# A change to a kernel

A Trainium2 kernel in raw Bass. Each change is traced through the code before it is run; then its result is given, and at the end why.

## The kernel

This version passes the check below. Parts that the changes do not touch are left out, as marked.

~~~python
from contextlib import ExitStack
import numpy as np
import concourse.bass as bass
from concourse import mybir
P = 128
F32 = mybir.dt.float32
I32 = mybir.dt.int32
U8 = mybir.dt.uint8
BF16 = mybir.dt.bfloat16
F16 = mybir.dt.float16
ALU = mybir.AluOpType
ACT = mybir.ActivationFunctionType
AX_X = mybir.AxisListType.X
EPS = 1e-5
SLOPE = 0.2
FAR = 1e30
BANK = 512
WIN = 42
U = 4
Q4 = 4
MAX_COUNT = 255.0
def build(nc, x, src, dst, edge_weight, W1, b1, Wt, bt, W2, b2, W, a, identity, below, spare, steps, out):
    N, D = x.shape
    E = src.shape[0]
    H = W1.shape[1]
    NT = (N + P - 1) // P
    REST = N - (NT - 1) * P
# ... lines 28 to 33 left out
    NC = -(-(N + WIN) // 4) * 4
    ROWS_IN = 100
    CI = ET // ROWS_IN
    W_ROW = H + 1
# ... lines 38 to 40 left out
    acc_src = [nc.dram_tensor(f"acc_src_{u}", (N + EP, W_ROW), F32, kind="Internal").ap() for u in range(U)]
    acc_dst = nc.dram_tensor("acc_dst", (N + EP, W_ROW), F32, kind="Internal").ap()
# ... lines 43 to 50 left out
    def rows(t):
        return P if t < NT - 1 else REST
    with ExitStack() as ctx:
        def sb(name, shape, dt=F32):
            return ctx.enter_context(nc.sbuf_tensor(name, shape, dt))
        def sem(name):
            return ctx.enter_context(nc.semaphore(name))
        ident = sb("ident", [P, P])
        x_sb = sb("x_sb", [P, NT, D])
        w2_sb = sb("w2_sb", [H, 2 * D])
        b2_row = sb("b2_row", [P, 2 * D])
        w_sb = sb("w_sb", [D, D])
        a_row = sb("a_row", [P, 2 * D])
        stats = sb("stats", [P, NT, 6])
        mean_var = sb("mean_var", [P, NT, 2])
        std = sb("std", [P, NT, 1])
        rstd = sb("rstd", [P, NT, 1])
        until_nodes = ctx.enter_context(ExitStack())
        accT = until_nodes.enter_context(nc.sbuf_tensor("accT", [H, NC], F32, side="right"))
        cnt_row = until_nodes.enter_context(nc.sbuf_tensor("cnt_row", [1, NC], F32, side="right"))
        until_summed = ctx.enter_context(ExitStack())
        edges = until_summed.enter_context(nc.sbuf_tensor("edges", [EP, 6, ET], F32, side="right"))
# ... lines 73 to 76 left out
        psum = [ctx.enter_context(nc.psum_tensor(f"ps{i}", [P, BANK], F32)) for i in range(8)]
# ... lines 78 to 82 left out
        std_ready = sem("std_ready")
        var_ready = sem("var_ready")
        h_ready = sem("h_ready")
# ... lines 86 to 90 left out
        class Chain:
            def __init__(self):
                self.n = 0
            def __call__(self, eng, ins):
                self.n += 1
# ... lines 96 to 102 stand in the diff
            for t in range(NT):
                last = dve.bn_aggr(mean_var[:, t, :], stats[:, t, :])
# ... lines 105 to 117 stand in the diff
            h_sb = esb("h_sb", [P, NT, D])
            w1a = esb("w1a", [D + 1, H])
            w1b = esb("w1b", [D, H])
            hT = esb("hT", [D + 1, NT, P])
            BT = 5
# ... lines 123 to 152 left out
            with nc.Block() as block:
# ... lines 154 to 201 left out
                def _(sp):
# ... lines 203 to 243 left out
                    for b in range(NT // BT):
# ... lines 245 to 250 left out
                        ):
                            lo = b * BT * P
                            whole = BT if b < NT // BT - 1 else BT - 1
                            sp.dma_start(table[lo:lo + whole * P, :].rearrange("(t p) h -> p t h", p=P),
                                         of[:, 0:whole, :]).then_inc(stored[q], 16)
                            n += 1
                            if whole < BT:
                                sp.dma_start(table[lo + whole * P:N, :], of[0:REST, whole, :]).then_inc(stored[q], 16)
                                n += 1
                        assert n == STORES or b == NT // BT - 1
                    last = (NT // BT - 1) % 2
                    for q in range(2):
                        batches = (NT // BT + 1 - q) // 2
                        sp.wait_ge(stored[q], 16 * STORES * (batches + (q == last)))
                @block.gpsimd
                def _(pool):
                    pool.memset(accT[:, :], 0.0).then_inc(zeros_set, 1)
                    pool.memset(cnt_row[:, :], 0.0)
                    pool.memset(cols[:, :, :].rearrange("p t n -> p (t n)").bitcast(I32), 0)
                @block.scalar
                def _(act):
                    act.wait_ge(var_ready, 1)
                    nc.scalar.activation(std[:, :, :], mean_var[:, :, 1:2], ACT.Sqrt).then_inc(std_ready, 1)
# ... lines 274 to 283 left out
                    for acc in acc_src:
                        for k in range(2):
                            act.dma_start(acc.rearrange("(k p c) w -> k p (c w)", k=2, p=EP)[k], accT[0:EP, 0:(N + EP) // EP // 2 * W_ROW])\
                                .then_inc(zeroed, 16)
                            n += 1
                    for k in range(3):
                        act.dma_start(q_parts[k][N:NC, :], accT[0:NC - N, 0:H // 2].bitcast(BF16))\
# ... lines 291 to 293 left out
                    act.wait_ge(zeroed, 16 * n)
                @block.vector
                def _(dve):
                    dve.memset(x_sb[:, NT - 1, :], 0.0).then_inc(tail_set, 1)
# ... lines 298 to 304 stand in the diff
                    dve.wait_ge(w_ready, 1)
                    split(dve, raw[:, 2, :], t_rest[:, :], [t_3[:, k, :] for k in range(3)]).then_inc(w_ready, 1)
                    for t in range(NT):
                        dve.wait_ge(hT_ready, t + 1)
                        dve.tensor_copy(hT[0:D, t, :], psum[t % 2][0:D, 0:P]).then_inc(hT_used, 1)
                        if t >= 1:
                            copy_pq(dve, t - 1)
                    copy_pq(dve, NT - 1)
                    place_edges(dve)
                @block.tensor
                def _(pe):
                    pe.wait_ge(loaded, 160)
                    pe.wait_ge(h_ready, 1)
                    for t in range(NT + 1):
                        if t < NT:
                            if t >= 2:
                                pe.wait_ge(hT_used, t - 1)
                            pe.transpose(psum[t % 2][0:D, 0:P], h_sb[:, t, :], ident[:, :]).then_inc(hT_ready, 1)
# ... lines 323 to 332 left out
                    for k in range(3):
                        for c in range(0, CI, U):
# ... lines 335 to 337 left out
                            for v in range(U):
                                last = pe.transpose(psum[4 + n % 4][0:EP, v * ROWS_IN:(v + 1) * ROWS_IN],
                                                    raw[:, k, (c + v) * EP:(c + v + 1) * EP],
                                                    ident[0:ROWS_IN, 0:ROWS_IN])
                            last.then_inc(turned, 1)
# ... lines 343 to 352 left out
        with ExitStack() as mid:
            def msb(name, shape, dt=F32):
                return mid.enter_context(nc.sbuf_tensor(name, shape, dt))
            def msem(name):
                return mid.enter_context(nc.semaphore(name))
# ... lines 358 to 385 left out
            AT_CNT, AT_MULT = 64, 128
            PER = -(-NT // 3)
            CHUNKS = [(b, min(PER, NT - b)) for b in range(0, NT, PER)]
            NCH = len(CHUNKS)
# ... lines 390 to 416 left out
            own = msem("own")
# ... lines 418 to 423 left out
            with nc.Block() as block:
# ... lines 425 to 493 left out
                    def step(ins, r, q, k):
                        ins.then_inc(own, 1)
                        dve.wait_ge(own, (r * Q4 + q) * OWN + k)
# ... lines 497 to 641 left out
                def _(pe):
# ... lines 643 to 675 left out
                    def count_pairs(r, q, chunks):
                        g, s = r * Q4 + q, q % 2
                        pe.wait_ge(pair_hot_ready, g + 1)
                        for c in chunks:
                            b, n = CHUNKS[c]
                            past(pe, pairs_used, g * NCH + (c - 1))
                            for u in range(U):
                                last = pe.matmul(ps_pair[(NCH * q + c) % 2][:, 0:n * WIN], src_hot[:, s, u, :],
                                                 pair_hot[:, s, u, b * WIN:(b + n) * WIN],
                                                 start=(u == 0), stop=(u == U - 1))
                            last.then_inc(pairs_ready, 1)
                    def sum_rows(r, q):
# ... lines 688 to 702 left out
                        for u in range(U):
                            last = pe.matmul(ps_dst[0:EP, AT_MULT + u:AT_MULT + u + 1], equal_b[:, s, u, :],
                                             ones[:, :], start=True, stop=True)
                        last.then_inc(summed, 1)
# ... lines 707 to 711 left out
                    def work(r):
                        for q in range(Q4):
# ... lines 714 to 717 left out
                            sum_rows(r, q)
                            if exists(r, q + 3):
                                time_part(*after(r, q + 3))
# ... lines 721 to 762 stand in the diff
            return eng.If(eng.value_load(flag_i[0:1, 0:1], min_val=0, max_val=1) == 1)
        with ExitStack() as gen:
            def gsb(name, shape, dt=F32):
                return gen.enter_context(nc.sbuf_tensor(name, shape, dt))
            def gsem(name):
                return gen.enter_context(nc.semaphore(name))
            g_zeros = gsb("g_zeros", [EP, N])
# ... lines 770 to 803 left out
            with nc.Block() as block:
                @block.sync
                def _(sp):
# ... lines 807 to 856 left out
                def _(dve):
                    with if_general(dve):
                        dve.wait_ge(g_loaded, 64)
                        OWN_G = 2 + 3 * U + 2
                        with dve.Fori(0, G) as g:
                            def step(k, ins):
                                ins.then_inc(g_own, 1)
                                dve.wait_ge(g_own, g * OWN_G + k)
# ... lines 865 to 877 left out
                            for u in range(U):
# ... lines 879 to 892 left out
                                if u == 0:
                                    dve.wait_ge(g_fetched, (g + 1) * (2 * U * 16))
                                    dve.wait_ge(g_temb_out, g + 1)
                                    dve.tensor_tensor(g_rows[:, 0, :, :], g_rows[:, 0, :, :], g_rows[:, 1, :, :],
                                                      ALU.add).then_inc(g_half, 1)
                                    dve.wait_ge(g_half, g + 1)
                                    dve.tensor_tensor(g_rows[:, 0, :, :], g_rows[:, 0, :, :], g_temb[:, :, :],
                                                      ALU.add).then_inc(g_pre, 1)
# ... lines 901 to 909 left out
                def _(act):
                    with if_general(act):
                        with act.Fori(0, G) as g:
                            act.wait_ge(g_temb_in, g + 1)
                            nc.scalar.activation(g_temb[:, :, :], g_temb[:, :, :], ACT.Silu).then_inc(g_temb_out, 1)
                            act.wait_ge(g_pre, g + 1)
                            nc.scalar.activation(g_hid[:, :, :], g_rows[:, 0, :, :], ACT.Silu).then_inc(g_hid_ready, 1)
                            act.wait_ge(g_summed, (g + 1) * U)
                            for k in range(2):
                                last = nc.scalar.copy(g_sums[:, k, :, 0:H],
                                                      psum[2 + k][0:EP, :].rearrange("p (u h) -> p u h", u=U))
                            last.then_inc(g_sums_ready, 1)
                @block.tensor
                def _(pe):
                    with if_general(pe):
                        with pe.Fori(0, G) as g:
                            pe.wait_ge(g_keys, g + 1)
                            for k in range(2):
                                for u in range(U):
                                    last = pe.transpose(psum[k][0:EP, u * EP:(u + 1) * EP],
                                                        g_key[:, k, u:u + 1].to_broadcast([EP, EP]),
                                                        ident[0:EP, 0:EP])
                            last.then_inc(g_turned, 1)
                            pe.wait_ge(g_hid_ready, g + 1)
                            for u in range(U):
                                pe.wait_ge(g_equal_ready, g * U + (u + 1))
                                for k in range(2):
                                    last = pe.matmul(psum[2 + k][0:EP, u * H:(u + 1) * H], g_equal[:, k, :],
# ... lines 938 to 1105 stand in the diff
        GROW = 1.0 / SLOPE - 1.0
# ... lines 1107 to 1112 stand in the diff
        src_grown = sb("src_grown", [P, NT])
        total = sb("total", [P, 2, 2])
        far = sb("far", [P, 1])
# ... lines 1116 to 1121 stand in the diff
        cnt_loaded = sem("cnt_loaded")
        relu_ready = sem("relu_ready")
        score_ready = sem("score_ready")
        shift_ready = sem("shift_ready")
# ... lines 1126 to 1137 left out
        CN = [(lo, min(BANK, N - lo)) for lo in range(0, N, BANK)]
        assert len(CN) <= 7
        def tiles_scalar(act, counts, general):
# ... lines 1141 to 1148 left out
            def relu(t):
# ... lines 1150 to 1152 left out
                nc.scalar.activation(weight[0:n, t % QS, :], s2_row[0:n, 0:N], ACT.Relu,
                                     bias=src_grown[0:n, t:t + 1], scale=GROW).then_inc(relu_ready, 1)
# ... lines 1155 to 1170 left out
        def tiles_vector(dve, counts, general):
            def largest(t):
# ... lines 1173 to 1175 left out
                def step(k, ins):
                    ins.then_inc(own_way, 1)
                    dve.wait_ge(own_way, t * OWN_D + k)
# ... lines 1179 to 1181 left out
                step(2, dve.tensor_tensor(z[:, 1:2], z[:, 0:1], from_src[0:n, t:t + 1], ALU.add))
                step(3, dve.scalar_tensor_tensor(z[:, 2:3], z[:, 1:2], SLOPE, z[:, 1:2], ALU.mult, ALU.max))
                dve.scalar_tensor_tensor(shift[0:n, t:t + 1], from_src[0:n, t:t + 1], SLOPE, z[:, 2:3],
                                         ALU.mult, ALU.subtract).then_inc(shift_ready, 1)
            def weigh(t):
                n, q = rows(t), t % 2
# ... lines 1188 to 1191 left out
                own_step(t, 1, dve.scalar_tensor_tensor(w, w, BOUND, counts(t), ALU.min, ALU.mult,
                                                        accum_out=total[0:n, q, 0:1]))
                own_step(t, 2, dve.tensor_scalar(total[0:n, q, 0:1], total[0:n, q, 0:1], 0.5, None, ALU.max))
                own_step(t, 3, dve.reciprocal(total[0:n, q, 1:2], total[0:n, q, 0:1]))
                dve.tensor_scalar(gain[0:n, q, :], hh[0:n, t, :], total[0:n, q, 1:2], None,
                                  ALU.mult).then_inc(gain_ready, 1)
            def own_step(t, k, ins):
                ins.then_inc(own_weigh, 1)
                dve.wait_ge(own_weigh, t * OWN_W + k)
# ... lines 1201 to 1206 stand in the diff
                weigh(t)
                if general and t + 1 < NT:
                    largest(t + 1)
        def from_bytes(t):
            return cols[0:rows(t), t, 0:N]
        def from_dram(t):
            return cnt[0:rows(t), :]
        with nc.Block() as block:
            @block.sync
            def _(sp):
                with if_general(sp):
                    for t in range(NT):
                        n = rows(t)
                        if t >= 1:
                            sp.wait_ge(gain_ready, t)
                        sp.dma_start(cnt[0:n, :],
                                     pairs[t * P * N:(t * P + n) * N, :].rearrange("(p d) o -> p (d o)", p=n))\
                            .then_inc(cnt_loaded, 16)
                    sp.wait_ge(cnt_loaded, 16 * NT)
                full = (NT - 1) * P
                sp.wait_ge(y_ready, NT)
                sp.dma_start(out[0:full, :].rearrange("(t p) d -> p t d", p=P), y[:, 0:NT - 1, :]).then_inc(written, 16)
                sp.dma_start(out[full:N, :], y[0:REST, NT - 1, :]).then_inc(written, 16)
                sp.wait_ge(written, 32)
            @block.gpsimd
            def _(pool):
                for t in range(NT):
                    n = rows(t)
                    pool.wait_ge(relu_ready, t + 1)
                    pool.tensor_tensor(weight[0:n, t % QS, :], weight[0:n, t % QS, :], s2_row[0:n, 0:N],
                                       ALU.add).then_inc(score_ready, 1)
# ... lines 1238 to 1243 stand in the diff
                    tiles_vector(dve, from_bytes, False)
                dve.wait_ge(spread, NT)
                for c, (lo, n) in enumerate(CN):
                    dve.tensor_scalar(low[:, lo:lo + n], psum[c][0:D, 0:n], 0.0, None, ALU.min).then_inc(low_ready, 1)
                for c, (lo, n) in enumerate(CN):
                    dve.wait_ge(exp_ready, c + 1)
                    chain(dve, dve.tensor_scalar(low[:, lo:lo + n], low[:, lo:lo + n], -1.0, None, ALU.add))
                    dve.scalar_tensor_tensor(act_out[:, lo:lo + n], psum[c][0:D, 0:n], 0.0, low[:, lo:lo + n],
                                             ALU.max, ALU.add).then_inc(elu_ready, 1)
                for t in range(NT):
                    n = rows(t)
                    dve.wait_ge(yT_ready, t + 1)
                    dve.tensor_tensor(y[0:n, t, :], psum[t % 2][0:n, 0:D], x1[0:n, t, :], ALU.add)\
# ... lines 1257 to 1263 stand in the diff
                    tiles_scalar(act, from_dram, True)
                with act.Else():
                    tiles_scalar(act, from_bytes, False)
                for c, (lo, n) in enumerate(CN):
                    act.wait_ge(low_ready, c + 1)
# ... lines 1269 to 1274 stand in the diff
                    for c, (lo, m) in enumerate(CN):
                        last = pe.matmul(psum[c][0:D, 0:m], gain[0:n, q, :], weight[0:n, t % QS, lo:lo + m],
                                         start=(t == 0), stop=(t == NT - 1))
                    last.then_inc(spread, 1)
                pe.wait_ge(elu_ready, len(CN))
                for t in range(NT):
                    n = rows(t)
                    if t >= 2:
                        pe.wait_ge(y_ready, t - 1)
                    pe.transpose(psum[t % 2][0:n, 0:D], act_out[:, t * P:t * P + n], ident[0:D, 0:D])\
                        .then_inc(yT_ready, 1)
INPUTS = ["x", "src", "dst", "edge_weight", "L0_gnn_W1", "L0_gnn_b1", "L0_gnn_Wt", "L0_gnn_bt", "L0_gnn_W2",
          "L0_gnn_b2", "L1_gnn_W", "L1_gnn_a"]
def constants(N, E):
    rows = max(k for k in range(1, P + 1) if E % k == 0)
    p = np.arange(rows)
# ... lines 1291 to 1296 left out
def kernel(**inputs):
# ... lines 1298 to 1300 left out
    N, D = arrays["x"].shape
# ... lines 1302 to 1311 left out
~~~

## The check

Each version is built for the chip and then run in the instruction-level simulator with its race detector on. The run must end, and the outputs must be finite and agree with the reference within bounds. A version can fail by a data race, a semaphore race, a deadlock, NaN or inf, wrong values, a read of memory that it has not written, or a refusal by the build. The simulator fills memory that was never written with NaN and refuses most reads of bytes that still belong to an earlier tile. The race detector takes semaphore waits and drains, with what follows from them, as order. Queue order serves between TensorE's matmuls and transposes, except in the row-tile case below; on another engine it does not order a compute instruction's write after an earlier compute instruction's read, whatever the distance. It also counts as data races, when nothing orders them, two engines on one PSUM bank and 32-partition quadrant, reads included; two matmuls from different row tiles of one tiling mode into one bank and quadrant; and two Pool instructions in which different Q7 cores both read or both write the same 16 partitions, the cores being counted from each operand's start partition. A wait on an engine's compute instruction covers its earlier compute instructions. Most reads of SBUF or PSUM bytes last written under another tensor's name are refused, padding included.

## Change 1, to the kernel above

~~~diff
--- before.py
+++ after.py
@@ -96,7 +96,7 @@
                 ins.then_inc(dve_step, 1)
                 eng.wait_ge(dve_step, self.n)
         chain = Chain()
-        def layer_norm(dve, step, rows_in, h_sb, which):
+        def layer_norm(dve, step, rows_in, h_sb):
             for t in range(NT):
                 last = dve.bn_stats(stats[:, t, :], rows_in[:, t, :])
             step(dve, last)
@@ -105,13 +105,12 @@
             step(dve, last)
             dve.tensor_scalar(mean_var[:, :, 1:2], mean_var[:, :, 1:2], EPS, None,
                               ALU.add).then_inc(var_ready, 1)
-            dve.wait_ge(std_ready, 1 + which)
+            dve.wait_ge(std_ready, 1)
             step(dve, dve.reciprocal(rstd[:, :, :], std[:, :, :]))
             step(dve, dve.tensor_tensor(h_sb[:, :, :], rows_in[:, :, :],
                                         mean_var[:, :, 0:1].to_broadcast([P, NT, D]), ALU.subtract))
-            step(dve, dve.tensor_tensor(h_sb[:, :, :], h_sb[:, :, :],
-                                        rstd[:, :, :].to_broadcast([P, NT, D]), ALU.mult))
-            dve.tensor_scalar(h_sb[:, :, :], h_sb[:, :, :], 0.0, None, ALU.max).then_inc(h_ready, 1)
+            dve.scalar_tensor_tensor(h_sb[:, :, :], h_sb[:, :, :], 0.0, rstd[:, :, :].to_broadcast([P, NT, D]),
+                                     ALU.max, ALU.mult).then_inc(h_ready, 1)
         with ExitStack() as early:
             def esb(name, shape, dt=F32):
                 return early.enter_context(nc.sbuf_tensor(name, shape, dt))
@@ -298,7 +297,7 @@
                     dve.memset(hT[D:D + 1, :, :], 1.0)
                     windows(dve)
                     dve.wait_ge(loaded, 160)
-                    layer_norm(dve, chain, x_sb, h_sb, 0)
+                    layer_norm(dve, chain, x_sb, h_sb)
                     dve.wait_ge(w_loaded, 32)
                     split(dve, w_f[:, :, :], t_rest[0:1, 0:2 * H].rearrange("p (a h) -> p a h", a=2),
                           [w_3[:, :, k, :] for k in range(3)]).then_inc(w_ready, 1)
@@ -721,42 +720,206 @@
                             if exists(r, q + 2):
                                 turn(*after(r, q + 2))
                     rounds(pe, work, R)
-        s_sb = sb("s_sb", [P, NT, W_ROW])
-        def load_sums(sp, tables, done):
-            full = (NT - 1) * P
-            for u in range(U):
-                sp.dma_start(tables[:, u, 0:NT - 1, :],
-                             acc_src[u][0:full, :].rearrange("(t p) w -> p t w", p=P)).then_inc(done, 16)
-                sp.dma_start(tables[0:REST, u, NT - 1, :], acc_src[u][full:N, :]).then_inc(done, 16)
-        def join_tables(dve, tables):
-            for u in range(1, U):
-                chain(dve, dve.tensor_tensor(s_sb[:, :, :], (tables[:, 0] if u == 1 else s_sb)[:, :, :],
-                                             tables[:, u, :, :], ALU.add))
+        CT = BANK // P
+        CH = [(t, min(CT, NT - t)) for t in range(0, NT, CT)]
+        x1 = sb("x1", [P, NT, D])
+        h2T = sb("h2T", [D, NT * P])
+        from_src = sb("from_src", [P, NT])
+        s2_row = sb("s2_row", [P, N])
+        cnt_src = sb("cnt_src", [P, NT])
+        class Update:
+            def __init__(self, name, stack, LS):
+                self.LS = LS
+                def usb(what, shape):
+                    return stack.enter_context(nc.sbuf_tensor(f"{what}_{name}", shape, F32))
+                def usem(what):
+                    return stack.enter_context(nc.semaphore(f"{what}_{name}"))
+                self.tables = usb("tables", [P, LS, U, CT, W_ROW])
+                self.sum_src = usb("sum_src", [P, 2, CT, H])
+                self.sT = usb("sT", [H, 2, CT * P])
+                self.normed = usb("normed", [P, 2, CT, D])
+                self.w_srcT = usb("w_srcT", [D, P + 1])
+                self.a_col = usb("a_col", [D, 2])
+                self.a_rep = usb("a_rep", [D, P])
+                self.a_loaded = usem("a_loaded")
+                self.a_ready = usem("a_ready")
+                self.v_in = usem("v_in")
+                self.v_ready = usem("v_ready")
+                self.tables_loaded = [usem(f"tables_loaded_{k}") for k in range(LS)]
+                self.joined = usem("joined")
+                self.sT_in = usem("sT_in")
+                self.sT_ready = usem("sT_ready")
+                self.up_ready = usem("up_ready")
+                self.x1_ready = usem("x1_ready")
+                self.var_ready = usem("var_ready")
+                self.std_ready = usem("std_ready")
+                self.normed_ready = usem("normed_ready")
+                self.h2T_in = usem("h2T_in")
+                self.h2T_ready = usem("h2T_ready")
+                self.s2_in = usem("s2_in")
+                self.s2_ready = usem("s2_ready")
+                self.from_ready = usem("from_ready")
+                self.own = usem("own")
+            def sync(self, sp):
+                LS = self.LS
+                for k in range(2):
+                    sp.dma_start(self.a_col[:, k:k + 1], a[0:1, k * D:(k + 1) * D].rearrange("o d -> d o"),
+                                 allow_slow_non_contiguous=True).then_inc(self.a_loaded, 16)
+                for c, (t, k) in enumerate(CH):
+                    if c >= LS:
+                        sp.wait_ge(self.joined, c - LS + 1)
+                    for u in range(U):
+                        of = acc_src[u][t * P:t * P + k * P, :] if rows(t + k - 1) == P else acc_src[u][t * P:N, :]
+                        n = P if k > 1 else rows(t)
+                        sp.dma_start(self.tables[0:n, c % LS, u, 0:k, :], of.rearrange("(t p) w -> p t w", p=n))\
+                            .then_inc(self.tables_loaded[c % LS], 16)
+            def vector(self, dve):
+                LS = self.LS
+                m = 0
+                def step(ins):
+                    nonlocal m
+                    m += 1
+                    ins.then_inc(self.own, 1)
+                    dve.wait_ge(self.own, m)
+                dve.wait_ge(self.a_loaded, 32)
+                dve.tensor_copy(self.a_rep[:, :], self.a_col[:, 1:2].to_broadcast([D, P])).then_inc(self.a_ready, 1)
+                for c, (t, k) in enumerate(CH):
+                    n = P if k > 1 else rows(t)
+                    tiles = slice(t, t + k)
+                    four = self.tables[0:n, c % LS, :, 0:k, :]
+                    s = self.sum_src[0:n, c % 2, 0:k, :]
+                    dve.wait_ge(self.tables_loaded[c % LS], (c // LS + 1) * U * 16)
+                    if c >= 2:
+                        dve.wait_ge(self.sT_in, c - 1)
+                    step(dve.tensor_tensor(four[:, 0:2], four[:, 0:2], four[:, 2:4], ALU.add))
+                    dve.tensor_tensor(cnt_src[0:n, tiles], four[:, 0, :, H], four[:, 1, :, H], ALU.add)
+                    dve.tensor_tensor(s, four[:, 0, :, 0:H], four[:, 1, :, 0:H], ALU.add).then_inc(self.joined, 1)
+                    dve.wait_ge(self.joined, c + 1)
+                    of = x1[0:n, tiles, :]
+                    step(dve.tensor_tensor(of, b2_row[0:n, 0:D].unsqueeze(1).to_broadcast([n, k, D]),
+                                           cnt_src[0:n, tiles].unsqueeze(2).to_broadcast([n, k, D]), ALU.mult))
+                    step(dve.tensor_tensor(of, of, x_sb[0:n, tiles, :], ALU.add))
+                    dve.wait_ge(self.up_ready, c + 1)
+                    dve.tensor_tensor(of, of, psum[2 + c % 2][0:n, 0:k * D].rearrange("p (t d) -> p t d", t=k),
+                                      ALU.add).then_inc(self.x1_ready, 1)
+                    dve.wait_ge(self.x1_ready, c + 1)
+                    for j in range(t, t + k):
+                        last = dve.bn_stats(stats[0:n, j, :], x1[0:n, j, :])
+                    step(last)
+                    for j in range(t, t + k):
+                        last = dve.bn_aggr(mean_var[0:n, j, :], stats[0:n, j, :])
+                    step(last)
+                    dve.tensor_scalar(mean_var[0:n, tiles, 1:2], mean_var[0:n, tiles, 1:2], EPS, None,
+                                      ALU.add).then_inc(self.var_ready, 1)
+                    h = self.normed[0:n, c % 2, 0:k, :]
+                    if c >= 2:
+                        dve.wait_ge(self.h2T_in, c - 1)
+                    step(dve.tensor_tensor(h, of, mean_var[0:n, tiles, 0:1].to_broadcast([n, k, D]), ALU.subtract))
+                    dve.wait_ge(self.std_ready, c + 1)
+                    step(dve.reciprocal(rstd[0:n, tiles, :], std[0:n, tiles, :]))
+                    dve.scalar_tensor_tensor(h, h, 0.0, rstd[0:n, tiles, :].to_broadcast([n, k, D]),
+                                             ALU.max, ALU.mult).then_inc(self.normed_ready, 1)
+                dve.wait_ge(self.s2_in, len(CH))
+                dve.tensor_copy(from_src[:, 0:NT - 1], psum[7][:, 0:NT - 1])
+                dve.tensor_copy(from_src[0:REST, NT - 1:NT], psum[7][0:REST, NT - 1:NT]).then_inc(self.from_ready, 1)
+            def scalar(self, act):
+                act.wait_ge(self.v_in, 1)
+                nc.scalar.copy(self.w_srcT[:, :], psum[6][0:D, 0:P + 1]).then_inc(self.v_ready, 1)
+                for c in range(len(CH) + 1):
+                    if c < len(CH):
+                        t, k = CH[c]
+                        n = k * P if k > 1 else rows(t)
+                        act.wait_ge(self.sT_in, c + 1)
+                        if c >= 2:
+                            act.wait_ge(self.up_ready, c - 1)
+                        nc.scalar.copy(self.sT[:, c % 2, 0:n], psum[c % 2][:, 0:n]).then_inc(self.sT_ready, 1)
+                    if c >= 1:
+                        t, k = CH[c - 1]
+                        n = k * P if k > 1 else rows(t)
+                        of = slice(t * P, t * P + n)
+                        act.wait_ge(self.h2T_in, c)
+                        nc.scalar.copy(h2T[:, of], psum[4][0:D, 0:n]).then_inc(self.h2T_ready, 1)
+                        act.wait_ge(self.s2_in, c)
+                        nc.scalar.copy(s2_row[:, of], psum[5][:, 0:n]).then_inc(self.s2_ready, 1)
+                    if c < len(CH):
+                        t, k = CH[c]
+                        n = P if k > 1 else rows(t)
+                        act.wait_ge(self.var_ready, c + 1)
+                        nc.scalar.activation(std[0:n, t:t + k, :], mean_var[0:n, t:t + k, 1:2],
+                                             ACT.Sqrt).then_inc(self.std_ready, 1)
+            def tensor(self, pe):
+                pe.wait_ge(self.a_ready, 1)
+                pe.matmul(psum[6][0:D, 0:P], w_sb[:, :], self.a_rep[:, :], start=True, stop=True)
+                pe.matmul(psum[6][0:D, P:P + 1], w_sb[:, :], self.a_col[:, 0:1], start=True, stop=True)\
+                    .then_inc(self.v_in, 1)
+                for c in range(len(CH) + 1):
+                    if c < len(CH):
+                        t, k = CH[c]
+                        pe.wait_ge(self.joined, c + 1)
+                        if c >= 2:
+                            pe.wait_ge(self.sT_ready, c - 1)
+                        for j in range(k):
+                            n = rows(t + j)
+                            last = pe.transpose(psum[c % 2][:, j * P:j * P + n], self.sum_src[0:n, c % 2, j, :],
+                                                ident[0:n, 0:n])
+                        last.then_inc(self.sT_in, 1)
+                        pe.wait_ge(self.sT_ready, c + 1)
+                        if c >= 2:
+                            pe.wait_ge(self.x1_ready, c - 1)
+                        for j in range(k):
+                            n = rows(t + j)
+                            of = slice((t + j) * P, (t + j) * P + n)
+                            to = psum[2 + c % 2][0:n, j * D:(j + 1) * D]
+                            pe.matmul(to, self.sT[:, c % 2, j * P:j * P + n], w2_sb[:, 0:D], start=True, stop=False)
+                            pe.matmul(to, accT[:, of], w2_sb[:, D:2 * D], start=False, stop=False)
+                            last = pe.matmul(to, cnt_row[:, of], b2_row[0:1, D:2 * D], start=False, stop=True)
+                        last.then_inc(self.up_ready, 1)
+                    if c >= 1:
+                        t, k = CH[c - 1]
+                        pe.wait_ge(self.normed_ready, c)
+                        pe.wait_ge(self.v_ready, 1)
+                        if c >= 2:
+                            pe.wait_ge(self.h2T_ready, c - 1)
+                        for j in range(k):
+                            n = rows(t + j)
+                            last = pe.transpose(psum[4][0:D, j * P:j * P + n], self.normed[0:n, (c - 1) % 2, j, :],
+                                                ident[0:n, 0:n])
+                        last.then_inc(self.h2T_in, 1)
+                        pe.wait_ge(self.h2T_ready, c)
+                        if c >= 2:
+                            pe.wait_ge(self.s2_ready, c - 1)
+                        for j in range(k):
+                            n = rows(t + j)
+                            pe.matmul(psum[7][0:n, t + j:t + j + 1], h2T[:, (t + j) * P:(t + j) * P + n],
+                                      self.w_srcT[:, P:P + 1], start=True, stop=True)
+                        n = k * P if k > 1 else rows(t)
+                        pe.matmul(psum[5][:, 0:n], self.w_srcT[:, 0:P], h2T[:, t * P:t * P + n],
+                                  start=True, stop=True).then_inc(self.s2_in, 1)
         with ExitStack() as looking:
-            tables = looking.enter_context(nc.sbuf_tensor("tables", [P, U, NT, W_ROW], F32))
             most = looking.enter_context(nc.sbuf_tensor("most", [P, 1], F32))
-            tail_clear = looking.enter_context(nc.semaphore("tail_clear"))
-            tables_loaded = looking.enter_context(nc.semaphore("tables_loaded"))
             most_ready = looking.enter_context(nc.semaphore("most_ready"))
             most_turned = looking.enter_context(nc.semaphore("most_turned"))
+            update = Update("fast", looking, 3)
             with nc.Block() as block:
                 @block.sync
                 def _(sp):
-                    sp.wait_ge(tail_clear, 1)
-                    load_sums(sp, tables, tables_loaded)
+                    update.sync(sp)
                 @block.vector
                 def _(dve):
-                    dve.memset(tables[:, :, NT - 1, :], 0.0).then_inc(tail_clear, 1)
-                    dve.wait_ge(tables_loaded, 2 * U * 16)
-                    join_tables(dve, tables)
-                    dve.tensor_reduce(most[:, :], s_sb[:, :, H], AX_X, ALU.max).then_inc(most_ready, 1)
+                    chain(dve, dve.memset(cnt_src[:, :], 0.0))
+                    update.vector(dve)
+                    dve.tensor_reduce(most[:, :], cnt_src[:, :], AX_X, ALU.max).then_inc(most_ready, 1)
                     dve.wait_ge(most_turned, 1)
                     chain(dve, dve.tensor_reduce(flag[:, 1:2], psum[0][0:1, 0:P], AX_X, ALU.max))
                     dve.tensor_scalar(flag[:, 2:3], flag[:, 0:1], WIN - 0.5, None, ALU.is_gt)
                     chain(dve, dve.tensor_scalar(flag[:, 3:4], flag[:, 1:2], MAX_COUNT + 0.5, None, ALU.is_gt))
                     chain(dve, dve.tensor_tensor(flag_i[:, :], flag[:, 2:3], flag[:, 3:4], ALU.max))
+                @block.scalar
+                def _(act):
+                    update.scalar(act)
                 @block.tensor
                 def _(pe):
+                    update.tensor(pe)
                     pe.wait_ge(most_ready, 1)
                     pe.transpose(psum[0][0:1, 0:P], most[:, 0:1], ident[:, :]).then_inc(most_turned, 1)
         def if_general(eng):
@@ -938,168 +1101,48 @@
                                                      g_hid[:, u, :], start=True, stop=True)
                                 last.then_inc(g_summed, 1)
         with ExitStack() as turn_back:
-            tables = turn_back.enter_context(nc.sbuf_tensor("tables_2", [P, U, NT, W_ROW], F32))
             by_dst = turn_back.enter_context(nc.sbuf_tensor("by_dst", [P, NT, W_ROW], F32))
-            tail_clear_2 = turn_back.enter_context(nc.semaphore("tail_clear_2"))
-            tables_loaded_2 = turn_back.enter_context(nc.semaphore("tables_loaded_2"))
+            by_dst_loaded = turn_back.enter_context(nc.semaphore("by_dst_loaded"))
             dst_turned = turn_back.enter_context(nc.semaphore("dst_turned"))
-            joined = turn_back.enter_context(nc.semaphore("joined"))
             dst_taken = turn_back.enter_context(nc.semaphore("dst_taken"))
+            again = Update("general", turn_back, 2)
             with nc.Block() as block:
                 @block.sync
                 def _(sp):
                     with if_general(sp):
-                        sp.wait_ge(tail_clear_2, 1)
-                        load_sums(sp, tables, tables_loaded_2)
                         full = (NT - 1) * P
                         sp.dma_start(by_dst[:, 0:NT - 1, :], acc_dst[0:full, :].rearrange("(t p) w -> p t w", p=P))\
-                            .then_inc(tables_loaded_2, 16)
-                        sp.dma_start(by_dst[0:REST, NT - 1, :], acc_dst[full:N, :]).then_inc(tables_loaded_2, 16)
+                            .then_inc(by_dst_loaded, 16)
+                        sp.dma_start(by_dst[0:REST, NT - 1, :], acc_dst[full:N, :]).then_inc(by_dst_loaded, 16)
+                        again.sync(sp)
                 @block.vector
                 def _(dve):
                     with if_general(dve):
-                        dve.memset(by_dst[:, NT - 1, :], 0.0)
-                        dve.memset(tables[:, :, NT - 1, :], 0.0).then_inc(tail_clear_2, 1)
-                        dve.wait_ge(tables_loaded_2, (2 * U + 2) * 16)
-                        for u in range(1, U):
-                            dve.tensor_tensor(s_sb[:, :, :], (tables[:, 0] if u == 1 else s_sb)[:, :, :],
-                                              tables[:, u, :, :], ALU.add).then_inc(joined, 1)
-                            dve.wait_ge(joined, u)
                         for t in range(NT):
                             n = rows(t)
                             dve.wait_ge(dst_turned, t + 1)
                             dve.tensor_copy(accT[:, t * P:t * P + n], psum[t % 2][:, 0:n])
                             dve.tensor_copy(cnt_row[:, t * P:t * P + n], psum[t % 2][0:1, P:P + n])\
                                 .then_inc(dst_taken, 1)
+                        again.vector(dve)
+                @block.scalar
+                def _(act):
+                    with if_general(act):
+                        again.scalar(act)
                 @block.tensor
                 def _(pe):
                     with if_general(pe):
-                        pe.wait_ge(tables_loaded_2, (2 * U + 2) * 16)
+                        pe.wait_ge(by_dst_loaded, 32)
                         for t in range(NT):
+                            n = rows(t)
                             if t >= 2:
                                 pe.wait_ge(dst_taken, t - 1)
-                            pe.transpose(psum[t % 2][:, 0:P], by_dst[:, t, 0:H], ident[:, :])
-                            pe.transpose(psum[t % 2][0:1, P:2 * P], by_dst[:, t, H:H + 1], ident[:, :])\
+                            pe.transpose(psum[t % 2][:, 0:n], by_dst[0:n, t, 0:H], ident[0:n, 0:n])
+                            pe.transpose(psum[t % 2][0:1, P:P + n], by_dst[0:n, t, H:H + 1], ident[0:n, 0:n])\
                                 .then_inc(dst_turned, 1)
+                        pe.wait_ge(dst_taken, NT)
+                        again.tensor(pe)
         until_summed.close()
-        x1 = sb("x1", [P, NT, D])
-        hh = sb("hh", [P, NT, D])
-        from_src = sb("from_src", [P, NT])
-        nodes_summed = sem("nodes_summed")
-        sT_ready = sem("sT_ready")
-        sT_used = sem("sT_used")
-        up_ready = sem("up_ready")
-        up_used = sem("up_used")
-        NP = NT * P
-        CH = [(c, min(BANK, NP - c)) for c in range(0, NP, BANK)]
-        late = ctx.enter_context(ExitStack())
-        s2_row = sb("s2_row", [P, NP])
-        with ExitStack() as back:
-            def bsb(name, shape, dt=F32):
-                return back.enter_context(nc.sbuf_tensor(name, shape, dt))
-            h_sb = bsb("h2_sb", [P, NT, D])
-            sT = bsb("sT", [P, 2, P])
-            h2T = bsb("h2T", [D, NT, P])
-            w_src = bsb("w_src", [D, D + 1])
-            a_col = bsb("a_col", [D, 2])
-            a_rep = bsb("a_rep", [D, P])
-            v_rep = bsb("v_rep", [D, P])
-            col_loaded = sem("col_loaded")
-            rep_ready = sem("rep_ready")
-            wT_ready = sem("wT_ready")
-            wT_used = sem("wT_used")
-            h2T_ready = sem("h2T_ready")
-            h2T_used = sem("h2T_used")
-            hh_ready = sem("hh_ready")
-            hh_used = sem("hh_used")
-            s2_ready = sem("s2_ready")
-            s2_used = sem("s2_used")
-            with nc.Block() as block:
-                @block.sync
-                def _(sp):
-                    for k in range(2):
-                        sp.dma_start(a_col[:, k:k + 1], a[0:1, k * D:(k + 1) * D].rearrange("o d -> d o"),
-                                     allow_slow_non_contiguous=True).then_inc(col_loaded, 16)
-                @block.vector
-                def _(dve):
-                    chain(dve, dve.memset(x1[:, NT - 1, :], 0.0))
-                    for t in range(NT):
-                        n = rows(t)
-                        dve.wait_ge(up_ready, t + 1)
-                        dve.tensor_tensor(x1[0:n, t, :], psum[2 + t % 2][0:n, 0:D], x_sb[0:n, t, :],
-                                          ALU.add).then_inc(up_used, 1)
-                        dve.wait_ge(up_used, t + 1)
-                        last = dve.scalar_tensor_tensor(x1[0:n, t, :], b2_row[0:n, 0:D], s_sb[0:n, t, H:H + 1],
-                                                        x1[0:n, t, :], ALU.mult, ALU.add)
-                    chain(dve, last)
-                    dve.wait_ge(col_loaded, 32)
-                    dve.tensor_copy(a_rep[:, :], a_col[:, 1:2].to_broadcast([D, P])).then_inc(rep_ready, 1)
-                    layer_norm(dve, chain, x1, h_sb, 1)
-                    dve.wait_ge(wT_ready, 1)
-                    dve.tensor_copy(w_src[:, :], psum[4][0:D, 0:D + 1])
-                    dve.tensor_copy(v_rep[:, :], psum[4][0:D, P:2 * P]).then_inc(wT_used, 1)
-                    for t in range(NT):
-                        dve.wait_ge(h2T_ready, t + 1)
-                        dve.tensor_copy(h2T[:, t, :], psum[t % 2][0:D, 0:P]).then_inc(h2T_used, 1)
-                    for t in range(NT):
-                        dve.wait_ge(hh_ready, t + 1)
-                        dve.tensor_copy(hh[:, t, :], psum[2 + t % 2][:, 0:D])
-                        dve.tensor_copy(from_src[:, t:t + 1], psum[2 + t % 2][:, D:D + 1]).then_inc(hh_used, 1)
-                @block.scalar
-                def _(act):
-                    for t in range(NT):
-                        act.wait_ge(sT_ready, t + 1)
-                        if t >= 2:
-                            act.wait_ge(up_ready, t - 1)
-                        nc.scalar.copy(sT[:, t % 2, :], psum[t % 2][:, 0:P]).then_inc(sT_used, 1)
-                    act.wait_ge(var_ready, 2)
-                    nc.scalar.activation(std[:, :, :], mean_var[:, :, 1:2], ACT.Sqrt).then_inc(std_ready, 1)
-                    for c, (lo, n) in enumerate(CH):
-                        act.wait_ge(s2_ready, c + 1)
-                        nc.scalar.copy(s2_row[:, lo:lo + n], psum[6 + c % 2][:, 0:n]).then_inc(s2_used, 1)
-                @block.tensor
-                def _(pe):
-                    for t in range(NT + 1):
-                        if t < NT:
-                            if t >= 2:
-                                pe.wait_ge(sT_used, t - 1)
-                            pe.transpose(psum[t % 2][:, 0:P], s_sb[:, t, 0:H], ident[:, :]).then_inc(sT_ready, 1)
-                        if t >= 1:
-                            u = t - 1
-                            pe.wait_ge(sT_used, u + 1)
-                            if u >= 2:
-                                pe.wait_ge(up_used, u - 1)
-                            n = rows(u)
-                            of = slice(u * P, u * P + n)
-                            pe.matmul(psum[2 + u % 2][0:n, 0:D], sT[:, u % 2, 0:n], w2_sb[:, 0:D],
-                                      start=True, stop=False)
-                            pe.matmul(psum[2 + u % 2][0:n, 0:D], accT[:, of], w2_sb[:, D:2 * D],
-                                      start=False, stop=False)
-                            pe.matmul(psum[2 + u % 2][0:n, 0:D], cnt_row[:, of], b2_row[0:1, D:2 * D],
-                                      start=False, stop=True).then_inc(up_ready, 1)
-                    pe.wait_ge(rep_ready, 1)
-                    pe.transpose(psum[4][0:D, 0:D], w_sb[:, :], ident[0:D, 0:D])
-                    pe.matmul(psum[4][0:D, D:D + 1], w_sb[:, :], a_col[:, 0:1], start=True, stop=True)
-                    pe.matmul(psum[4][0:D, P:2 * P], w_sb[:, :], a_rep[:, :], start=True, stop=True)\
-                        .then_inc(wT_ready, 1)
-                    pe.wait_ge(h_ready, 2)
-                    for t in range(NT):
-                        if t >= 2:
-                            pe.wait_ge(h2T_used, t - 1)
-                        pe.transpose(psum[t % 2][0:D, 0:P], h_sb[:, t, :], ident[:, :]).then_inc(h2T_ready, 1)
-                    pe.wait_ge(wT_used, 1)
-                    pe.wait_ge(h2T_used, NT)
-                    for c, (lo, n) in enumerate(CH):
-                        if c >= 2:
-                            pe.wait_ge(s2_used, c - 1)
-                        pe.matmul(psum[6 + c % 2][:, 0:n], v_rep[:, :],
-                                  h2T[:, :, :].rearrange("d t p -> d (t p)")[:, lo:lo + n], start=True, stop=True)\
-                            .then_inc(s2_ready, 1)
-                    for t in range(NT):
-                        if t >= 2:
-                            pe.wait_ge(hh_used, t - 1)
-                        pe.matmul(psum[2 + t % 2][:, 0:D + 1], h2T[:, t, :], w_src[:, :], start=True, stop=True)\
-                            .then_inc(hh_ready, 1)
         until_nodes.close()
         QS = 4
         PS = 3
@@ -1107,6 +1150,8 @@
         BOUND = 1e30
         weight = sb("weight", [P, QS, N])
         cnt = sb("cnt", [P, N])
+        hh = sb("hh", [P, NT, D])
+        wT = sb("wT", [D, D])
         apart = sb("apart", [P, PS, N], BF16)
         best = sb("best", [P, NT, 3])
         shift = sb("shift", [P, NT])
@@ -1116,6 +1161,11 @@
         gain = sb("gain", [P, 2, D])
         low, act_out = cnt[0:D, :], weight[0:D, 1, :]
         y = weight[:, 0, 0:NT * D].rearrange("p (t d) -> p t d", t=NT)
+        HH = [(t, min(7, NT - t)) for t in range(0, NT, 7)]
+        wT_in = sem("wT_in")
+        wT_ready = sem("wT_ready")
+        hh_in = sem("hh_in")
+        hh_used = sem("hh_used")
         src_ready = sem("src_ready")
         far_set = sem("far_set")
         apart_ready = sem("apart_ready")
@@ -1201,6 +1251,17 @@
             largest(0)
             if not general:
                 largest(1)
+            for b, (t, k) in enumerate(HH):
+                n = rows(t + k - 1)
+                dve.wait_ge(hh_in, b + 1)
+                if n < P and k > 1:
+                    dve.tensor_copy(hh[:, t:t + k - 1, :],
+                                    psum[3 + b][:, 0:(k - 1) * D].rearrange("p (t d) -> p t d", d=D))
+                    dve.tensor_copy(hh[0:n, t + k - 1, :], psum[3 + b][0:n, (k - 1) * D:k * D]).then_inc(hh_used, 1)
+                else:
+                    dve.tensor_copy(hh[0:n, t:t + k, :],
+                                    psum[3 + b][0:n, 0:k * D].rearrange("p (t d) -> p t d", d=D)).then_inc(hh_used, 1)
+            dve.wait_ge(hh_used, len(HH))
             for t in range(NT):
                 if not general and t + 2 < NT:
                     largest(t + 2)
@@ -1238,6 +1299,8 @@
             @block.vector
             def _(dve):
                 dve.memset(far[:, :], FAR).then_inc(far_set, 1)
+                dve.wait_ge(wT_in, 1)
+                dve.tensor_copy(wT[:, :], psum[7][0:D, 0:D]).then_inc(wT_ready, 1)
                 with if_general(dve):
                     tiles_vector(dve, from_dram, True)
                 with dve.Else():
@@ -1257,7 +1320,8 @@
                         .then_inc(y_ready, 1)
             @block.scalar
             def _(act):
-                nc.scalar.mul(src_grown[:, :], from_src[:, :], GROW).then_inc(src_ready, 1)
+                nc.scalar.mul(src_grown[:, 0:NT - 1], from_src[:, 0:NT - 1], GROW)
+                nc.scalar.mul(src_grown[0:REST, NT - 1:NT], from_src[0:REST, NT - 1:NT], GROW).then_inc(src_ready, 1)
                 act.wait_ge(src_ready, 1)
                 act.wait_ge(far_set, 1)
                 with if_general(act):
@@ -1269,6 +1333,15 @@
                     nc.scalar.activation(low[:, lo:lo + n], low[:, lo:lo + n], ACT.Exp).then_inc(exp_ready, 1)
             @block.tensor
             def _(pe):
+                pe.transpose(psum[7][0:D, 0:D], w_sb[:, :], ident[0:D, 0:D]).then_inc(wT_in, 1)
+                pe.wait_ge(wT_ready, 1)
+                for b, (t, k) in enumerate(HH):
+                    for j in range(k):
+                        n = rows(t + j)
+                        last = pe.matmul(psum[3 + b][0:n, j * D:(j + 1) * D], h2T[:, (t + j) * P:(t + j) * P + n],
+                                         wT[:, :], start=True, stop=True)
+                    last.then_inc(hh_in, 1)
+                pe.wait_ge(hh_used, len(HH))
                 for t in range(NT):
                     n, q = rows(t), t % 2
                     pe.wait_ge(gain_ready, t + 1)
~~~

### Trace

1. Inventory, in diff order.
- `layer_norm` loses `which`; its last two DVE operations become one `scalar_tensor_tensor` on `h_sb`.
- `s_sb`, `load_sums` and `join_tables` go. New: `CH`, `x1`, `h2T`, `from_src`, `s2_row` [P,N], `cnt_src`, and class `Update` with its own buffers and semaphores, on PSUM banks 0 to 7.
- The looking block runs `Update("fast", 3)`, then `most` through bank 0.
- The turn_back block loads `by_dst` alone, refills `accT` and `cnt_row`, then runs `Update("general", 2)` under the If.
- The old back block goes. `hh` and `wT` move to the last block, on banks 7 and 3+b, with `wT_in`, `wT_ready`, `hh_in` and `hh_used`.
- `src_grown` is written in two pieces.

2. Layer norm. `h_sb` is subtracted under `step`, `rstd` under `step`, then `(h max 0) * rstd`. Since rstd is positive, this equals relu(h*rstd). `std_ready` reaches 1 from the one activation, `h_ready` becomes 1, and PE waits for 1. The second uses (2 and 2) went with the old block. Values and waits agree.

3. Shapes. The store loop with `BT = 5` and `whole = BT - 1` on its last trip makes NT a multiple of 5, and `len(CN) <= 7` keeps it at 28 or less. The new code needs the last chunk either full or with k = 1: `n = P if k > 1 else rows(t)`. NT = 25 gives CH = (0,4) ... (20,4), (24,1), and NT = 5 gives (0,4), (4,1). NT = 10, 15 or 20 with a partial last tile would break the rearrange with p = 128. N is not printed; the code is written for k = 1. NT = 25, D = 64, H = 128 are used below as the fitting working sizes.

4. Table ring, fast, LS = 3. Chunks 0, 1, 2 load without a wait; chunk 3 waits `joined >= 1`, chunk 6 waits 4. DVE waits `tables_loaded[c % 3]` for 64, and 128 at chunk 3. Can chunk 3's increments meet chunk 0's wait? They are issued after `joined` 1, which DVE raises after that wait. Each slot has its semaphore and the full count of four DMAs is awaited, so no partial count serves. `joined` sits on the last reader and covers the `cnt_src` add before it.

5. DVE chunk. The first add of `four` is under `step`; both following adds read its result. `s` is written at c = 2 after `sT_in >= 1`, which covers PE's transposes of chunk 0. `cnt_src` is read after `joined >= c+1`. The three x1 operations each have a wait. `stats` to `mean_var` has a step. The EPS add writes column 1:2 and the subtraction reads column 0:1, so these do not overlap. `rstd` follows `std_ready >= c+1`; the last multiply follows both steps. `normed[:, c % 2]` at c = 2 waits `h2T_in >= 1`. No DVE write lands on bytes with an unordered DVE read.

6. PSUM. Banks 0/1: PE chunk 2 waits `sT_ready >= 1`. Banks 2/3: PE chunk 2 waits `x1_ready >= 1`. Bank 4: before chunk index 1's transposes, at c = 2, `h2T_ready >= 1`. Bank 5: `s2_ready >= 1` likewise. Bank 6: ACT copies after `v_in`, and nothing writes it again there. Bank 7: PE writes columns 0 to 24, and DVE reads after `s2_in >= 7`. Do the repeated `start=True` groups in bank 2 harm sums? Per the Trainium skill's PSUM page, a start clears written bits, not data, over the bank; each group of three ends before the next starts, so finished sums stay.

7. `sT[:, c % 2]` is overwritten by ACT at c = 2 after `up_ready >= 1`, which covers the matmuls reading it.

8. Cycle? PE at c = 1: transposes chunk 1, needs `sT_ready` 2, sums, then needs `normed_ready` 1. ACT at c = 0 ends with the Sqrt of chunk 0, so DVE finishes chunk 0 and joins chunk 1. ACT at c = 1 copies sT, then waits `h2T_in` 1, which PE issues after `normed_ready` 1. DVE chunk 1 waits `up_ready` 2, already ahead on PE, then `std_ready` 2, behind ACT's s2 copy, which PE feeds. Middle trips repeat this; at c = 7 only chunk 6's second half is left. No cycle.

9. Values. `w_sb.T @ a_rep` and `w_sb.T @ a_col[:,0]` are what the old bank 4 held; s2 and from_src use the same operands as before. x1 = b2*cnt + x + the three matmuls, only reordered. `most` reduces all rows of `cnt_src`, memset to 0 under `chain` first. PE's transpose into bank 0 follows `sT_ready` 7.

10. General. `by_dst[0:n]` is transposed with `ident[0:n, 0:n]`, so the removed memset leaves no unwritten rows read. `dst_taken >= NT` orders `accT` and `cnt_row` before the sums and frees banks 0 and 1. ACT enters the same If for `again.scalar`. Semaphores are separate, and `m` starts anew. In the fast block `accT` is already complete from the earlier stage or at least memset.

11. New operands: every engine operand starts at partition 0. A PSUM input appears once per DVE instruction. `four[:, 0:2]` has three free dimensions, which fits a three-pattern 3-D layout. DMAs touch SBUF and DRAM only.

12. Space. Old turn_back over the base: 51600 + 12900 + 12900 = 77400. New persistent: x1 6400, h2T 12800, s2_row about 12500, small 200, near 31900. Fast adds 24768 + 4096 + 4096 + 2048 + about 1040, total near 68000. General adds 16512 + 11280 + 12900, near 72600. Both are below the old peak. The gen stage rises by about 19000 from its own unseen sum, with the old peak far above its printed tensors. Last block: `s_sb` 12900 leaves, h2T 12800, `wT` 256 and `cnt_src` 100 come, while s2_row shrinks with N; the net change is at most 256 bytes.

13. Last block. PE transposes w into bank 7, waits `wT_ready`, and fills banks 3 to 6 (HH = 0, 7, 14, 21). DVE's last copy splits tile 24 to REST rows. Could spread matmuls, banks 0 to 6, meet these reads? `pe.wait_ge(hh_used, len(HH))` closes that. DVE waits `hh_used` before `weigh` reads `hh`. The unwritten rows of `from_src` at NT-1 are avoided by the split `mul` and by `from_src[0:n, ...]` in `largest`. Whether left-out lines use `late`, `NP` or the wider s2_row cannot be seen.

14. Forecast: no printed access lacks order or a writer. The riskiest new access is the reuse of banks 3 to 6 for `hh` before the spread sums, closed by PE's `hh_used` wait. What remains is the size assumption of step 3 and unseen names. A pass is expected.

Verdict before the run: it passes the check (chance of passing: 77 in 100).

### Result

The version passed the check.

## Why change 1 passed

A near version failed with a data race:

~~~text
RaceCondition: Single-core race (core 0)
WRITE(tables_fast) without proper synchronization with prior op READ(tables_fast) which is DVE instruction #5364, but this WRITE is only synchronized with DVE instructions through #5363. The current op is SDMA packets on HWDGE queue of SP (qSPDynamicHW) engines 0,1,2,3,4,5,6,7,8,9,10,11,12,13,14,15 (#872 on engine 0).
Prior Instruction I-3453 : DVE TensorTensor out=[dt.float32@cnt_src_set:[[25, 128], [1, 4]]] in=[dt.float32@tables_fast_set+128:[[6192, 128], [129, 4]], dt.float32@tables_fast_set+644:[[6192, 128], [129, 4]]] op=AluOpType.add  update:S[own_fast]++1
[cut]
~~~

From that version to this one:

~~~diff
--- before.py
+++ after.py
@@ -793,6 +793,7 @@
                         dve.wait_ge(self.sT_in, c - 1)
                     step(dve.tensor_tensor(four[:, 0:2], four[:, 0:2], four[:, 2:4], ALU.add))
+                    dve.tensor_tensor(cnt_src[0:n, tiles], four[:, 0, :, H], four[:, 1, :, H], ALU.add)
                     dve.tensor_tensor(s, four[:, 0, :, 0:H], four[:, 1, :, 0:H], ALU.add).then_inc(self.joined, 1)
-                    step(dve.tensor_tensor(cnt_src[0:n, tiles], four[:, 0, :, H], four[:, 1, :, H], ALU.add))
+                    dve.wait_ge(self.joined, c + 1)
                     of = x1[0:n, tiles, :]
                     step(dve.tensor_tensor(of, b2_row[0:n, 0:D].unsqueeze(1).to_broadcast([n, k, D]),
~~~

The easiest place to break is the table ring. SP refills slot `c % LS` after only `sp.wait_ge(self.joined, c - LS + 1)`, so `joined` must prove the last DVE read of that slot complete, as it does when raised by the last DVE reader of that slot or by a later DVE compute instruction.

Here `dve.tensor_tensor(cnt_src[0:n, tiles], four[:, 0, :, H], four[:, 1, :, H], ALU.add)` stands before the `s` add that carries `.then_inc(self.joined, 1)`. By the check's rule, a wait on an engine's compute instruction covers its earlier compute instructions. `dve.wait_ge(self.joined, c + 1)` then orders `cnt_src` before the multiply that reads it.

The near version issued the count add after the `joined` increment and raised only `own_fast` with it. Its message names that read: the inputs at `tables_fast_set+128` and `+644` are column H = 128 of u = 0 and u = 1 (4 × 129 + 128 = 644) in slot 0, and the output is the first four of 25 counts. The SP write was ordered with DVE through #5363, likely the `s` add, but not with #5364. With three slots, the overwriting load is likely chunk 3's, admitted by `joined >= 1`.

On a chip. No chip run of this version is shown, and a pass in the simulator leaves that open.

The trace in hindsight. The forecast was right. Step 4 decided it: it traced SP's wait and stated that `joined` "sits on the last reader and covers the `cnt_src` add before it", which is exactly what the near version lacked. Step 14 ranked banks 3 to 6 as riskiest; that wait holds too. The message confirms 25 tiles and rows of 3 × 4 × 4 × 129 = 6192 elements, so the last chunk has k = 1 and step 3's size assumption stands. D = 64 remains a working size. Step 10 on `accT` in the fast block, step 12 on the gen stage and step 13 on `late` and `NP` rested on left-out lines; the pass settles them for this build.

To carry over. When DMA loads reuse a slot after a consumer's semaphore, list every instruction that reads the slot and check that the increment sits on the last one, on a later compute instruction of the same engine, or on or behind a wait or an explicit drain that covers them all, including small side reads such as a count column in the list.
